# A change to a kernel

A Trainium2 kernel in Tile. Each change is traced through the code before it is run; then its result is given, and at the end why.

## The inputs

The reference program's inputs, by name, type and shape:

~~~text
x: float32 [4, 512, 256]
ctx_1024: float32 [4, 1024, 256]
mask_BxSxS2_bf1: bool [4, 512, 1024]
L0_xattn_w_sim: float32 [768]
L0_xattn_b_sim: float32 [1]
L0_xattn_W_qv: float32 [1024, 256]
L0_xattn_b_qv: float32 [256]
L0_ffn_gate_w: float32 [12, 256]
L0_ffn_expert_bias: float32 [12]
L0_ffn_w1: float32 [8, 512, 256]
L0_ffn_w2: float32 [8, 256, 512]
L1_xattn_Wq: float32 [256, 256]
L1_xattn_Wkv: float32 [256, 512]
L1_xattn_Wo: float32 [256, 256]
L1_ffn_Wg: float32 [256, 8]
L1_ffn_alpha: float32 [8]
L1_ffn_ln_w: float32 [8, 256]
L1_ffn_ln_b: float32 [8, 256]
L1_ffn_fc1_w: float32 [8, 256, 1024]
L1_ffn_fc1_b: float32 [8, 1024]
L1_ffn_fc2_w: float32 [8, 1024, 256]
L1_ffn_fc2_b: float32 [8, 256]
~~~

## The kernel

This version passes the check below.

~~~python
from contextlib import ExitStack
import concourse.bass as bass
import concourse.tile as tile
from concourse import mybir
from concourse.masks import make_identity, make_upper_triangular
from concourse._compat import with_exitstack
F32 = mybir.dt.float32
BF16 = mybir.dt.bfloat16
I32 = mybir.dt.int32
U8 = mybir.dt.uint8
AF = mybir.ActivationFunctionType
ALU = mybir.AluOpType
AX = mybir.AxisListType
PSUM = bass.MemoryType.PSUM
P = 128
NB = 4
S = 512
NT = S // P
M = 1024
NJ = M // P
D = 256
NC = D // P
NH = 4
HD = 64
EX = 8
ET0 = 12
FF0 = 512
FF1 = 1024
EPS = 1e-5
REGION = NB * S
ROW = D + 2
TILES = NB * S * 2 // P + EX - 1
RING = 3
W1ROW = NC * FF1 + 2 * NC + FF1 // P
ATT_SCALE = 0.125
MASKED = 3.0e38
LEAST = -1.0e38
TAKEN = -3.0e38
GROUPS = ((28, 32), (35, 37))
@with_exitstack
def two_layers(ctx: ExitStack, tc: tile.TileContext, io, out):
    nc = tc.nc
    const = ctx.enter_context(tc.tile_pool(name="const", bufs=1))
    res = ctx.enter_context(tc.tile_pool(name="res", bufs=1))
    k8 = ctx.enter_context(tc.tile_pool(name="k8", bufs=6))
    big = ctx.enter_context(tc.tile_pool(name="big", bufs=2))
    k4 = ctx.enter_context(tc.tile_pool(name="k4", bufs=12))
    sm = ctx.enter_context(tc.tile_pool(name="sm", bufs=4))
    ps_s = ctx.enter_context(tc.tile_pool(name="ps_s", bufs=2, space=PSUM))
    ps_t = ctx.enter_context(tc.tile_pool(name="ps_t", bufs=2, space=PSUM))
    ps_m = ctx.enter_context(tc.tile_pool(name="ps_m", bufs=2, space=PSUM))
    dram = ctx.enter_context(tc.tile_pool(name="dram", bufs=1, space=bass.MemoryType.DRAM))
    def t8(shape, name, dt=F32):
        return k8.tile(shape, dt, tag="k8", name=name)
    def t4(shape, name, dt=F32):
        return k4.tile(shape, dt, tag="k4", name=name)
    def tbig(name):
        return big.tile([P, NJ, S], F32, tag="big", name=name)
    def tsmall(shape, tag, dt=F32):
        return sm.tile(shape, dt, tag=tag, name=tag, bufs=2 if tag[:3] in ("rt_", "tp_", "tt_") else None)
    def score_ps(name):
        return ps_s.tile([P, 2, 512], F32, tag="s", name=name)
    def tr_ps(name):
        return ps_t.tile([P, 512], F32, tag="t", name=name)
    def mm_ps(name):
        return ps_m.tile([P, 512], F32, tag="m", name=name)
    ident = const.tile([P, P], F32, tag="ident", name="ident")
    make_identity(nc, ident)
    ones = const.tile([P, P], F32, tag="ones", name="ones")
    nc.gpsimd.memset(ones, 1.0)
    eps = const.tile([P, 1], F32, tag="eps", name="eps")
    nc.gpsimd.memset(eps, EPS)
    desc_i = const.tile([P, ET0], I32, tag="desc_i", name="desc_i")
    nc.gpsimd.iota(desc_i, [[-1, ET0]], base=ET0, channel_multiplier=0)
    desc = const.tile([P, ET0], F32, tag="desc", name="desc")
    nc.gpsimd.tensor_copy(desc, desc_i)
    before = const.tile([P, P], F32, tag="before", name="before")
    make_upper_triangular(nc, before, 1.0, diag=False)
    token_i = const.tile([P, NB * NT + 1], I32, tag="token_i", name="token_i")
    nc.gpsimd.iota(token_i, [[P, NB * NT + 1]], base=0, channel_multiplier=1)
    token = const.tile([P, NB * NT + 1], F32, tag="token", name="token")
    nc.gpsimd.tensor_copy(token, token_i)
    spare = token[:, NB * NT : NB * NT + 1]
    spare_neg = const.tile([P, 1], F32, tag="spare_neg", name="spare_neg")
    nc.gpsimd.tensor_scalar(spare_neg, spare, -1.0, None, ALU.mult)
    base_i = const.tile([P, ET0], I32, tag="base_i", name="base_i")
    nc.gpsimd.iota(base_i, [[REGION, ET0]], base=0, channel_multiplier=0)
    base = const.tile([P, ET0], F32, tag="base", name="base")
    nc.gpsimd.tensor_copy(base, base_i)
    tile_i = const.tile([P, TILES], I32, tag="tile_i", name="tile_i")
    nc.gpsimd.iota(tile_i, [[1, TILES]], base=0, channel_multiplier=0)
    tile_f = const.tile([P, TILES], F32, tag="tile_f", name="tile_f")
    nc.gpsimd.tensor_copy(tile_f, tile_i)
    rows = dram.tile([EX * REGION, ROW], F32, tag="rows", name="rows")
    acc = dram.tile([NB * S + P, D], F32, tag="acc", name="acc")
    ys = dram.tile([2 * NB * S, D], F32, tag="ys", name="ys")
    zeros = t4([P, ROW], "zeros")
    nc.gpsimd.memset(zeros, 0.0)
    nc.gpsimd.dma_start(out=acc[NB * S :, :], in_=zeros[:, 0:D])
    def after(a, b, why):
        info = mybir.DependencyInfo(mybir.DependencyClass.Sync, mybir.DependencyReason.DATA)
        tc.add_manual_dep(a.ins, b.ins.name, info, reason=why)
    def small(name, shape, src, queue=nc.sync):
        t = const.tile(shape, F32, tag=name, name=name)
        queue.dma_start(out=t, in_=src)
        return t
    nc.scalar.activation(const.tile([P, 1], F32, tag="root", name="root"), eps, AF.Sqrt, bias=eps)
    x = []
    ctxT = []
    ctxn = {}
    def load_ctxn(b):
        t = t8([P, NJ, D], f"ctxn_{b}")
        nc.sync.dma_start(out=t, in_=io["ctx"][b].rearrange("(j p) d -> p j d", p=P))
        ctxn[b] = t
    def load_x(b):
        t = res.tile([P, NT, D], F32, tag=f"x{b}", name=f"x_{b}")
        nc.sync.dma_start(out=t, in_=io["x"][b].rearrange("(t p) d -> p t d", p=P))
        x.append(t)
    def load_ctxT(b):
        t = res.tile([P, NC, M], F32, tag=f"ctxT{b}", name=f"ctxT_{b}")
        ctxT.append(t)
        return nc.sync.dma_start(out=t, in_=io["ctxT"][b].rearrange("(c p) m -> p c m", p=P))
    load_x(0)
    wsim = small("wsim", [P, 3, NC], io["w_sim"], nc.scalar)
    bsim = small("bsim", [P, 1], io["b_sim"].partition_broadcast(P), nc.scalar)
    bqv = small("bqv", [P, D], io["b_qv"].partition_broadcast(P), nc.gpsimd)
    wsim_row = small("wsim_row", [P, D], io["w_sim_row"].partition_broadcast(P), nc.gpsimd)
    load_ctxT(0)
    load_x(1)
    load_ctxn(0)
    wqv = t8([P, 8, D], "wqv")
    nc.sync.dma_start(out=wqv, in_=io["W_qv"].rearrange("(k p) d -> p k d", p=P))
    load_ctxT(1)
    for b in range(2, NB):
        load_x(b)
        last_load = load_ctxT(b)
    gate_w = small("gate_w", [P, NC, ET0], io["gate_wT"].rearrange("(c p) e -> p c e", p=P))
    gate_b = small("gate_b", [ET0, 1], io["expert_bias"])
    wg = small("wg", [P, NC, EX], io["Wg"].rearrange("(c p) e -> p c e", p=P))
    alpha = small("alpha", [P, EX], io["alpha"].partition_broadcast(P))
    fc2b = small("fc2b", [EX, D], io["fc2_b"])
    wq = small("wq", [P, NC, D], io["Wq"].rearrange("(c p) n -> p c n", p=P))
    wkv = small("wkv", [P, NC, 2 * D], io["Wkv"].rearrange("(c p) n -> p c n", p=P))
    wo = small("wo", [P, NC, D], io["Wo"].rearrange("(c p) n -> p c n", p=P))
    fills = []
    for e in range(EX):
        i = nc.gpsimd.dma_start(
            out=rows[e * REGION : (e + 1) * REGION, :].rearrange("(p k) r -> p k r", p=P),
            in_=zeros.unsqueeze(1).to_broadcast([P, REGION // P, ROW]),
        )
        after(i, last_load, "the first loads go before")
        fills.append(i)
    ys_fill = nc.gpsimd.dma_start(
        out=ys[:, :].rearrange("(p k) d -> p k d", p=P),
        in_=zeros[:, 0:D].unsqueeze(1).to_broadcast([P, 2 * NB * S // P, D]),
    )
    after(ys_fill, last_load, "the first loads go before")
    def layernorm(src, name):
        st = tsmall([P, NT, 6], "ln_st")
        mv = tsmall([P, NT, 2], "ln_mv")
        for t in range(NT):
            nc.vector.bn_stats(out=st[:, t, :], in_=src[:, t, :])
            nc.vector.bn_aggr(out=mv[:, t, :], in_=st[:, t, :])
        sd = tsmall([P, NT], "ln_sd")
        nc.scalar.activation(sd, mv[:, :, 1], AF.Sqrt, bias=eps)
        rs = tsmall([P, NT], "ln_rs")
        nc.vector.reciprocal(rs, sd)
        dst = t4([P, NT, D], name)
        for t in range(NT):
            nc.vector.tensor_scalar(
                dst[:, t, :], src[:, t, :], mv[:, t, 0:1], rs[:, t : t + 1], ALU.subtract, ALU.mult
            )
        return dst
    def transposed(src, name):
        for c in range(NC):
            pt = tr_ps(f"{name}_{c}")
            for t in range(NT):
                nc.tensor.transpose(pt[:, bass.ts(t, P)], src[:, t, bass.ts(c, P)], ident)
            yield c, pt
    def to_sbuf(dst, src, name):
        for c, pt in transposed(src, name):
            if c % 2 == 0:
                nc.vector.tensor_copy(dst[:, c, :], pt)
            else:
                nc.scalar.copy(dst[:, c, :], pt)
        return dst
    def softmax_exp(dst, src, scale, negmax):
        tot = tsmall([P, 1], "sx_tot")
        nc.scalar.activation(dst, src, AF.Exp, bias=negmax, scale=scale, accum_out=tot)
        rt = tsmall([P, 1], "sx_rt")
        nc.vector.reciprocal(rt, tot)
        nc.vector.tensor_scalar(dst, dst, rt, None, ALU.mult)
    def turn_probs(dst, p, t, name):
        for g in range(2):
            pt = tr_ps(f"{name}_{g}")
            for j in range(4):
                nc.tensor.transpose(pt[:, bass.ts(j, P)], p[:, bass.ts(4 * g + j, P)], ident)
            d = dst[:, 4 * g : 4 * g + 4, bass.ts(t, P)]
            s = pt.rearrange("p (j n) -> p j n", n=P)
            if g == 0:
                nc.vector.tensor_copy(d, s)
            else:
                nc.scalar.copy(d, s)
    def sim_prep(b):
        xn = layernorm(x[b], f"xn0_{b}")
        eT = t4([P, NC, S], f"eT_{b}")
        qT = t4([P, NC, S], f"q0T_{b}")
        for c, pt in transposed(xn, f"eTp_{b}"):
            nc.vector.tensor_copy(eT[:, c, :], pt)
            nc.vector.tensor_scalar(
                qT[:, c, :], eT[:, c, :], wsim[:, 2, c : c + 1], wsim[:, 1, c : c + 1], ALU.mult, ALU.add
            )
        negmax = tsmall([P, NT], "s0_negmax")
        r = tsmall([P, NT], "s0_r")
        for t in range(NT):
            junk = t4([P, D], f"junk_{b}_{t}")
            nc.vector.tensor_tensor_reduce(
                junk, xn[:, t, :], wsim_row, 1.0, 0.0, ALU.mult, ALU.add, r[:, t : t + 1]
            )
        nc.gpsimd.tensor_tensor(x[b], x[b], bqv.unsqueeze(1).to_broadcast([P, NT, D]), ALU.add)
        return dict(b=b, xn=xn, eT=eT, qT=qT, negmax=negmax, r=r)
    def sim_scores(st, t):
        b = st["b"]
        sp = score_ps(f"s0_{b}_{t}")
        for c in range(NC):
            for h in range(2):
                nc.tensor.matmul(
                    sp[:, h, :], st["qT"][:, c, bass.ts(t, P)], ctxT[b][:, c, bass.ts(h, 512)],
                    start=(c == 0), stop=(c == NC - 1),
                )
        spf = sp.rearrange("p h n -> p (h n)")
        nm = st["negmax"][:, t : t + 1]
        nc.vector.tensor_reduce(nm, spf, AX.X, ALU.max, negate=True)
        p = t4([P, M], f"p0_{b}_{t}")
        softmax_exp(p, spf, 1.0, nm)
        return p
    def sim_finish(st):
        b, xn, eT, aT = st["b"], st["xn"], st["eT"], st["aT"]
        mx = tsmall([P, NT], "b0_mx")
        nc.vector.scalar_tensor_tensor(mx, st["r"], bsim, st["negmax"], ALU.add, ALU.subtract)
        m1 = tsmall([P, 1], "b0_m1")
        nc.vector.tensor_reduce(m1, mx, AX.X, ALU.max)
        gp = tr_ps(f"g0_{b}")
        nc.tensor.transpose(gp[0:1, 0:P], m1, ident)
        g = tsmall([1, 1], "b0_g")
        nc.vector.tensor_reduce(g, gp[0:1, 0:P], AX.X, ALU.max, negate=True)
        hq = t4([P, NC, S], f"hqT_{b}")
        eh = t4([P, NC, S], f"ehT_{b}")
        def attend(c):
            op = mm_ps(f"hq_{b}_{c}")
            for j in range(NJ):
                nc.tensor.matmul(
                    op, ctxn[b][:, j, bass.ts(c, P)], aT[:, j, :], start=(j == 0), stop=(j == NJ - 1)
                )
            nc.scalar.copy(hq[:, c, :], op)
            nc.vector.tensor_tensor(eh[:, c, :], op, eT[:, c, :], ALU.mult)
        attend(0)
        yield
        bp = tr_ps(f"gb0_{b}")
        nc.tensor.matmul(bp[:, 0:1], ones[0:1, :], g, start=True, stop=True)
        gb = tsmall([P, 1], "b0_gb")
        nc.vector.tensor_copy(gb, bp[:, 0:1])
        eb = tsmall([P, NT], "b0_eb")
        es = tsmall([P, 1], "b0_es")
        nc.scalar.activation(eb, mx, AF.Exp, bias=gb, accum_out=es)
        attend(1)
        yield
        hp = tr_ps(f"hc0_{b}")
        nc.tensor.matmul(hp[0:1, D : D + 1], es, ones[:, 0:1], start=True, stop=True)
        for t in range(NT):
            nc.tensor.matmul(
                hp[0:1, 0:D], eb[:, t : t + 1], xn[:, t, :], start=(t == 0), stop=(t == NT - 1)
            )
        rt = tsmall([1, 1], "b0_rt")
        nc.vector.reciprocal(rt, hp[0:1, D : D + 1])
        hr = sm.tile([1, D], F32, tag="b0_hr", name=f"b0_hr_{b}", bufs=1)
        nc.vector.tensor_scalar(hr, hp[0:1, 0:D], rt, None, ALU.mult)
        ops = {}
        def products(t, k, last):
            if not last:
                ops[t] = mm_ps(f"hcq_{b}_{t}")[:, 0:D]
            op = ops[t]
            for c in range(NC):
                for i, (l, w) in enumerate(k):
                    nc.tensor.matmul(
                        op, l[:, c, bass.ts(t, P)], w(c), start=(not last and c == 0 and i == 0),
                        stop=(last and c == NC - 1),
                    )
        late = [(hq, lambda c: wqv[:, 2 + c, :]), (eh, lambda c: wqv[:, 4 + c, :])]
        for t in range(2):
            products(t, late, False)
        yield
        hp = tr_ps(f"hcc0_{b}")
        for c in range(NC):
            nc.tensor.matmul(hp[:, c : c + 1], hr[:, bass.ts(c, P)], ones[0:1, 0:1], start=True, stop=True)
        hc = tsmall([P, NC], "b0_hc")
        nc.vector.tensor_copy(hc, hp[:, 0:NC])
        weff = sm.tile([P, NC, D], F32, tag="weff", name=f"weff_{b}", bufs=1)
        for c in range(NC):
            nc.vector.scalar_tensor_tensor(
                weff[:, c, :], wqv[:, 6 + c, :], hc[:, c : c + 1], wqv[:, c, :], ALU.mult, ALU.add
            )
        for t in range(NT):
            if t >= 2:
                products(t, late, False)
            products(t, [(eT, lambda c: weff[:, c, :])], True)
            nc.vector.tensor_tensor(x[b][:, t, :], ops[t], x[b][:, t, :], ALU.add)
        yield
    def layer0_attention():
        st, ps, routes = {0: sim_prep(0)}, {}, []
        def scores(b, t):
            ps[t] = sim_scores(st[b], t)
        def turns(b, t):
            if t == 0:
                st[b]["aT"] = tbig(f"a0T_{b}")
            turn_probs(st[b]["aT"], ps.pop(t), t, f"a0t_{b}_{t}")
        load_ctxn(1)
        scores(0, 0)
        scores(0, 1)
        turns(0, 0)
        scores(0, 2)
        turns(0, 1)
        scores(0, 3)
        st[1] = sim_prep(1)
        turns(0, 2)
        turns(0, 3)
        for b in range(NB):
            more = b + 1 < NB
            fin = sim_finish(st[b])
            next(fin)
            if more:
                scores(b + 1, 0)
            if routes:
                next(routes[-1])
            next(fin)
            if more:
                scores(b + 1, 1)
            next(fin)
            if more:
                turns(b + 1, 0)
            next(fin)
            r = route_steps(L0, b)
            routes.append(r)
            next(r)
            if more:
                scores(b + 1, 2)
                turns(b + 1, 1)
                scores(b + 1, 3)
                if b + 2 < NB:
                    load_ctxn(b + 2)
                    st[b + 2] = sim_prep(b + 2)
                turns(b + 1, 2)
                next(r)
                next(r)
                turns(b + 1, 3)
                next(r)
        return r
    def ctx_room(k, shape, name):
        return res.tile(shape, F32, tag=f"ctxT{k}", name=name)
    def mha_kv(b):
        kT = ctx_room(0, [P, NC, M], "kT_2") if b == 2 else t8([P, NC, M], f"kT_{b}")
        for n in range(NC):
            for h in range(2):
                op = mm_ps(f"k_{b}_{n}_{h}")
                for c in range(NC):
                    nc.tensor.matmul(
                        op, wkv[:, c, bass.ts(n, P)], ctxT[b][:, c, bass.ts(h, 512)],
                        start=(c == 0), stop=(c == NC - 1),
                    )
                if h == 0:
                    nc.scalar.copy(kT[:, n, bass.ts(h, 512)], op)
                else:
                    nc.vector.tensor_copy(kT[:, n, bass.ts(h, 512)], op)
        v = ctx_room(1, [P, NJ, D], "v_2") if b == 2 else t8([P, NJ, D], f"v_{b}")
        for g in range(NJ // 2):
            op = mm_ps(f"v_{b}_{g}")
            for k in range(2):
                for c in range(NC):
                    nc.tensor.matmul(
                        op[:, bass.ts(k, D)], ctxT[b][:, c, bass.ts(2 * g + k, P)], wkv[:, c, D : 2 * D],
                        start=(c == 0), stop=(c == NC - 1),
                    )
            d = v[:, 2 * g : 2 * g + 2, :].rearrange("p j n -> p (j n)")
            if g % 2 == 0:
                nc.vector.tensor_copy(d, op)
            else:
                nc.scalar.copy(d, op)
        return dict(b=b, kT=kT, v=v)
    def mha_q(st):
        b = st["b"]
        mask = t4([P, NT, M], f"mask_{b}", U8)
        nc.gpsimd.dma_start(out=mask, in_=io["mask"][b].rearrange("(t p) m -> p t m", p=P))
        xn = layernorm(x[b], f"xn2_{b}")
        yield
        xT = to_sbuf(t4([P, NC, S], f"xn2T_{b}"), xn, f"xn2Tp_{b}")
        yield
        qT = t4([P, NC, S], f"q2T_{b}")
        for n in range(NC):
            op = mm_ps(f"q_{b}_{n}")
            for c in range(NC):
                nc.tensor.matmul(
                    op, wq[:, c, bass.ts(n, P)], xT[:, c, :], start=(c == 0), stop=(c == NC - 1)
                )
            if n == 0:
                nc.vector.tensor_copy(qT[:, n, :], op)
            else:
                nc.scalar.copy(qT[:, n, :], op)
        st.update(qT=qT, mask=mask)
        yield
    def mha_scores(st, n, t):
        b = st["b"]
        if n == 0:
            if t == 0:
                st["mbias"] = t8([P, NT, M], f"mbias_{b}", BF16)
            nc.vector.tensor_scalar(
                st["mbias"][:, t, :], st["mask"][:, t, :], 1.0, MASKED, ALU.subtract, ALU.mult
            )
        sps = [score_ps(f"s2_{b}_{n}_{t}_{r}") for r in range(2)]
        for k in range(2):
            for r in range(2):
                at = slice(r * HD, r * HD + HD)
                nc.tensor.matmul(
                    sps[r][:, k, :], st["qT"][at, n, bass.ts(t, P)], st["kT"][at, n, bass.ts(k, 512)],
                    start=True, stop=True,
                )
        ps = []
        tot = sm.tile([P, 2], F32, tag="s2_tot", name=f"s2_tot_{b}_{n}_{t}", bufs=6)
        for r in range(2):
            p = t4([P, M], f"p2_{b}_{n}_{t}_{r}")
            nm = tsmall([P, 1], "s2_nm")
            nc.vector.tensor_tensor_reduce(
                p, sps[r].rearrange("p h n -> p (h n)"), st["mbias"][:, t, :],
                -ATT_SCALE, -ATT_SCALE * LEAST, ALU.add, ALU.min, nm,
            )
            nc.scalar.activation(p, p, AF.Exp, bias=nm, scale=-1.0, accum_out=tot[:, r : r + 1])
            ps.append(p)
        nc.vector.reciprocal(tot, tot)
        return ps, tot
    def mha_turn(aT, p, name, ev):
        for g in range(2):
            pt = tr_ps(f"{name}_{g}")
            for j in range(4):
                nc.tensor.transpose(pt[:, bass.ts(j, P)], p[:, bass.ts(4 * g + j, P)], ident)
            d = aT[:, 512 * g : 512 * g + 512]
            if ev + g == 0:
                nc.vector.tensor_copy(d, pt)
            else:
                nc.scalar.copy(d, pt)
    def mha_turns(st, n, t, ps):
        b = st["b"]
        aT = tbig(f"a2T_{b}_{n}_{t}").rearrange("p (r k) s -> p r (k s)", r=2)
        for r, p in enumerate(ps):
            yield aT
            mha_turn(aT[:, r, :], p, f"a2t_{b}_{n}_{t}_{r}", r)
        yield
    def mha_values(st, n, t, aT, tot):
        b = st["b"]
        op2 = mm_ps(f"o_{b}_{n}_{t}")
        op = op2[:, 0:P]
        rs = sm.tile([P, 2, HD], F32, tag="s2_rs", name=f"s2_rs_{b}_{n}_{t}", bufs=3)
        nc.gpsimd.tensor_copy(rs, tot.unsqueeze(2).to_broadcast([P, 2, HD]))
        for j in range(NJ):
            for r in range(2):
                nc.tensor.matmul(
                    op[r * HD : r * HD + HD, :], st["v"][:, j, bass.ts(2 * n + r, HD)], aT[:, r, bass.ts(j, P)],
                    start=(j == 0), stop=(j == NJ - 1),
                )
        if n == 0:
            st["oT"] = sm.tile([P, NC, P], F32, tag="oT", name=f"oT_{b}_{t}", bufs=1)
        nc.tensor.transpose(op2[:, P : 2 * P], rs.rearrange("p r h -> p (r h)"), ident)
        rT = sm.tile([P, P], F32, tag="s2_rT", name=f"s2_rT_{b}_{n}_{t}", bufs=2)
        nc.scalar.copy(rT, op2[:, P : 2 * P])
        nc.vector.tensor_tensor(st["oT"][:, n, :], op, rT, ALU.mult)
    def mha_out(st, t):
        b = st["b"]
        op = mm_ps(f"wo_{b}_{t}")[:, 0:D]
        for c in range(NC):
            nc.tensor.matmul(op, st["oT"][:, c, :], wo[:, c, :], start=(c == 0), stop=(c == NC - 1))
        nc.vector.tensor_tensor(x[b][:, t, :], op, x[b][:, t, :], ALU.add)
    def layer1_attention(sts):
        units = []
        for _ in mha_q(sts[0]):
            pass
        for b in range(NB):
            units += [(b, t, n) for t in range(NT) for n in range(NC)]
        ps, aTs = {}, {}
        route, queries = None, None
        for i in range(len(units) + 4):
            if i < len(units):
                b, t, n = units[i]
                ps[i] = mha_scores(sts[b], n, t)
            if 0 <= i - 2 < len(units):
                b, t, n = units[i - 2]
                turns = mha_turns(sts[b], n, t, ps[i - 2][0])
                aTs[i - 2] = next(turns)
                next(turns)
            if 0 <= i - 4 < len(units):
                b, t, n = units[i - 4]
                if n == NC - 1:
                    mha_out(sts[b], t)
            if 0 <= i - 3 < len(units):
                b, t, n = units[i - 3]
                mha_values(sts[b], n, t, aTs.pop(i - 3), ps.pop(i - 3)[1])
            if route:
                next(route, None)
            if queries:
                next(queries, None)
            if 0 <= i - 2 < len(units):
                next(turns)
            b = i // (2 * NT) + 1
            if b < NB and i % (2 * NT) == 2:
                queries = mha_q(sts[b] if b in sts else sts.setdefault(b, mha_kv(b)))
                next(queries)
            b, k = divmod(i - 11, 2 * NT)
            if k == 0 and 0 <= b < NB:
                route = route_steps(L1, b)
                next(route)
        for _ in route:
            pass
    def top2(lg, ne, pick):
        shape = [P, NT, ne]
        by_e = desc[:, ET0 - ne :].unsqueeze(1).to_broadcast(shape)
        def over(v):
            return v.unsqueeze(2).to_broadcast(shape)
        m = []
        l = lg
        for k in range(2):
            mk = tsmall([P, NT], f"tp_m{k}")
            nc.vector.tensor_reduce(mk, l, AX.X, ALU.max)
            o = pick[:, k]
            nc.vector.tensor_tensor(o, l, over(mk), ALU.is_equal)
            nc.vector.tensor_tensor(o, o, by_e, ALU.mult)
            at = tsmall([P, NT], f"tp_at{k}")
            nc.vector.tensor_reduce(at, o, AX.X, ALU.max)
            nc.vector.tensor_tensor(o, o, over(at), ALU.is_equal)
            m.append(mk)
            if k == 0:
                l = tsmall(shape, "tp_l")
                nc.vector.scalar_tensor_tensor(l, o, TAKEN, lg, ALU.mult, ALU.add)
        d = tsmall([P, NT], "tp_d")
        nc.vector.tensor_tensor(d, m[1], m[0], ALU.subtract)
        e = tsmall([P, NT], "tp_e")
        nc.scalar.activation(e, d, AF.Exp)
        den = tsmall([P, NT], "tp_den")
        nc.vector.tensor_scalar(den, e, 1.0, None, ALU.add)
        w = tsmall([P, 2, NT], "tp_w")
        nc.vector.reciprocal(w[:, 0], den)
        nc.vector.tensor_tensor(w[:, 1], e, w[:, 0], ALU.mult)
        return w
    class Layer:
        def __init__(self, n, ne, nf, w, bias):
            self.n, self.ne, self.nf, self.w, self.bias = n, ne, nf, w, bias
            self.run = []
            self.state = {}
    L0 = Layer(0, ET0, FF0 // P, gate_w, gate_b)
    L1 = Layer(1, EX, FF1 // P, wg, None)
    scatters, row_loads, y_stores = [], [], []
    def route_norm(L, b):
        st = tsmall([P, NT, 6], "ln_st")
        mv = tsmall([P, NT, 2], "ln_mv")
        for t in range(NT):
            nc.vector.bn_stats(out=st[:, t, :], in_=x[b][:, t, :])
            nc.vector.bn_aggr(out=mv[:, t, :], in_=st[:, t, :])
        sd = tsmall([P, NT], "ln_sd")
        nc.scalar.activation(sd, mv[:, :, 1], AF.Sqrt, bias=eps)
        rs = tsmall([P, NT], "ln_rs")
        nc.vector.reciprocal(rs, sd)
        buf = t8([P, 2, NT, ROW], f"rowbuf{L.n}_{b}")
        if L.n == 0:
            xn = buf[:, 0, :, 0:D]
        else:
            xn = t4([P, NT, D], f"xn3_{b}")
            v2 = tsmall([P, NT], "rt_v2")
            nc.vector.tensor_tensor(v2, mv[:, :, 1], rs, ALU.mult)
            nc.vector.tensor_tensor(v2, v2, rs, ALU.mult)
            sd2 = tsmall([P, NT], "rt_sd2")
            nc.scalar.activation(sd2, v2, AF.Sqrt, bias=eps)
            rz = tsmall([P, NT], "rt_rz")
            nc.vector.reciprocal(rz, sd2)
        for t in range(NT):
            nc.vector.tensor_scalar(
                xn[:, t, :], x[b][:, t, :], mv[:, t, 0:1], rs[:, t : t + 1], ALU.subtract, ALU.mult
            )
        for k in range(2):
            for t in range(NT):
                if L.n == 1:
                    nc.gpsimd.tensor_scalar(buf[:, k, t, 0:D], xn[:, t, :], rz[:, t : t + 1], None, ALU.mult)
                elif k == 1:
                    nc.gpsimd.tensor_copy(buf[:, 1, t, 0:D], xn[:, t, :])
            at = token[:, b * NT : (b + 1) * NT]
            if L.n == 0 and k == 1:
                nc.gpsimd.tensor_scalar(buf[:, k, :, D], at, float(NB * S), None, ALU.add)
            else:
                nc.gpsimd.tensor_copy(buf[:, k, :, D], at)
        L.state[b] = dict(xn=xn, buf=buf)
    def route_steps(L, b):
        ne = L.ne
        route_norm(L, b)
        yield
        if L.n == 1:
            yield
        xT = to_sbuf(t4([P, NC, S], f"xn{L.n}rT_{b}"), L.state[b]["xn"], f"xn{L.n}rTp_{b}")
        yield
        lt_ps = mm_ps(f"lgT{L.n}_{b}")[0:ne, :]
        for c in range(NC):
            nc.tensor.matmul(lt_ps, L.w[:, c, :], xT[:, c, :], start=(c == 0), stop=(c == NC - 1))
        lt = t4([ET0, S], f"lgTs{L.n}_{b}")[0:ne, :]
        if L.bias is not None:
            nc.vector.tensor_scalar(lt, lt_ps, L.bias, None, ALU.add)
        else:
            nc.vector.tensor_copy(lt, lt_ps)
        yield
        lgp = mm_ps(f"lg{L.n}_{b}")[:, 0 : NT * ne].rearrange("p (t e) -> p t e", e=ne)
        for t in range(NT):
            nc.tensor.transpose(lgp[:, t, :], lt[:, bass.ts(t, P)], ident[0:ne, 0:ne])
        lg = tsmall([P, NT, ne], "rt_lg")
        nc.vector.tensor_copy(lg, lgp)
        st = L.state.pop(b)
        buf, xn = st["buf"], st["xn"]
        shape = [P, 2, NT, ne]
        pick = tsmall(shape, "rt_pick")
        w = top2(lg, ne, pick)
        cnt = tsmall([P, NT, ne], "rt_cnt")
        nc.vector.tensor_tensor(cnt, pick[:, 0], pick[:, 1], ALU.add)
        yield
        if L.n == 1:
            yield
        pp = mm_ps(f"pos{L.n}_{b}")
        at_ps = pp[:, 0 : NT * ne].rearrange("p (t e) -> p t e", e=ne)
        tot = pp[:, NT * ne : 2 * NT * ne].rearrange("p (t e) -> p t e", e=ne)
        nc.tensor.matmul(at_ps, before, cnt, start=True, stop=True)
        nc.tensor.matmul(tot, ones, cnt, start=True, stop=True)
        r = const.tile([P, NT + 1, ne], F32, tag=f"run{L.n}{b}", name=f"run{L.n}_{b}")
        nc.vector.tensor_copy(r[:, 0, :], L.run[b - 1] if b else base[:, 0:ne])
        for t in range(NT):
            nc.vector.tensor_tensor(r[:, t + 1, :], tot[:, t, :], r[:, t, :], ALU.add)
        L.run.append(r[:, NT, :])
        at = tsmall([P, NT, ne], "rt_atp")
        nc.vector.tensor_tensor(at, at_ps, r[:, 0:NT, :], ALU.add)
        tmp = tsmall(shape, "rt_tmp")
        nc.vector.tensor_tensor(tmp, pick, at.unsqueeze(1).to_broadcast(shape), ALU.mult)
        pos = tsmall([P, 2, NT], "rt_pos")
        nc.vector.tensor_reduce(pos, tmp, AX.X, ALU.add)
        pos_i = tsmall([P, 2, NT], "rt_posi", I32)
        nc.vector.tensor_copy(pos_i, pos)
        wk = tsmall([P, 2, NT], "rt_wk")
        if L.n == 0:
            nc.vector.tensor_copy(buf[:, :, :, D + 1], w)
            nc.vector.tensor_reduce(wk, pick[:, :, :, EX:], AX.X, ALU.add)
            nc.vector.tensor_tensor(wk, wk, w, ALU.mult)
            wz = tsmall([P, NT], "rt_wz")
            nc.vector.tensor_tensor(wz, wk[:, 0], wk[:, 1], ALU.add)
        else:
            al = alpha.unsqueeze(1).unsqueeze(1).to_broadcast(shape)
            tmp2 = tsmall(shape, "rt_tmp2")
            nc.vector.tensor_tensor(tmp2, pick, al, ALU.mult)
            nc.vector.tensor_reduce(wk, tmp2, AX.X, ALU.add)
            nc.vector.tensor_tensor(wk, wk, w, ALU.mult)
            nc.vector.tensor_copy(buf[:, :, :, D + 1], wk)
        for k in range(2):
            for t in range(NT):
                i = nc.gpsimd.indirect_dma_start(
                    out=rows[:, :],
                    out_offset=bass.IndirectOffsetOnAxis(ap=pos_i[:, k, t : t + 1], axis=0),
                    in_=buf[:, k, t, :], in_offset=None,
                    bounds_check=EX * REGION - 1, oob_is_err=False,
                )
                if scatters:
                    tc.declare_no_dep(i.ins, group="rows", reason="no two tokens have the same row")
                for f in fills + row_loads:
                    after(i, f, "the rows are filled, and those of the other layer read, before")
                tc.add_to_no_dep_group("rows", i.ins)
                scatters.append(i)
        if L.n == 0:
            for t in range(NT):
                xs = x[b][:, t, :]
                nc.vector.scalar_tensor_tensor(xs, xn[:, t, :], wz[:, t : t + 1], xs, ALU.mult, ALU.add)
            yield
            return
        nc.vector.tensor_tensor(pick, pick, wk.unsqueeze(3).to_broadcast(shape), ALU.mult)
        comb = tsmall([P, NT, EX], "rt_comb")
        nc.vector.tensor_tensor(comb, pick[:, 0], pick[:, 1], ALU.add)
        yield
        cp = tr_ps(f"cT_{b}")
        for k in range(NT):
            nc.tensor.transpose(cp[0:EX, bass.ts(k, P)], comb[:, k, :], ident)
        cT = t4([EX, S], f"combT_{b}")
        nc.scalar.copy(cT, cp[0:EX, :])
        yield
        for k in range(0, NT, 2):
            op = mm_ps(f"b2_{b}_{k}")
            for j in range(2):
                nc.tensor.matmul(
                    op[:, bass.ts(j, D)], cT[:, bass.ts(k + j, P)], fc2b, start=True, stop=True
                )
            xs = x[b][:, k : k + 2, :]
            nc.vector.tensor_tensor(xs, op.rearrange("p (j d) -> p j d", d=D), xs, ALU.add)
        nc.sync.dma_start(out=acc[b * S : (b + 1) * S, :].rearrange("(t p) d -> p t d", p=P), in_=x[b])
        yield
    def tile_table(L):
        lim = L.run[NB - 1][:, 0:EX]
        big_shape = [P, TILES, EX]
        n = tsmall([P, EX], "tt_n")
        nc.vector.tensor_tensor(n, lim, base[:, 0:EX], ALU.subtract)
        nc.vector.tensor_scalar(n, n, float(P - 1), None, ALU.add)
        n_i = tsmall([P, EX], "tt_ni", I32)
        nc.vector.tensor_copy(n_i, n)
        nc.vector.tensor_scalar(n_i, n_i, 7, None, ALU.logical_shift_right)
        nt = tsmall([P, EX], "tt_nt")
        nc.vector.tensor_copy(nt, n_i)
        c = tsmall([P, EX], "tt_c")
        nc.vector.tensor_copy(c[:, 0:1], nt[:, 0:1])
        for e in range(1, EX):
            nc.vector.tensor_tensor(c[:, e : e + 1], c[:, e - 1 : e], nt[:, e : e + 1], ALU.add)
        past = t4(big_shape, f"tt_past{L.n}")
        nc.vector.tensor_tensor(
            past, c.unsqueeze(1).to_broadcast(big_shape), tile_f.unsqueeze(2).to_broadcast(big_shape), ALU.is_le
        )
        ef = const.tile([P, TILES], F32, tag="tt_ef", name=f"tt_ef{L.n}")
        nc.vector.tensor_reduce(ef, past, AX.X, ALU.add)
        nc.vector.tensor_scalar(ef, ef, float(EX - 1), None, ALU.min)
        step = tsmall([P, EX], "tt_step")
        nc.vector.tensor_scalar(step, nt, float(-P), float(REGION), ALU.mult, ALU.add)
        tmp = t4(big_shape, f"tt_tmp{L.n}")
        nc.vector.tensor_tensor(tmp, past, step.unsqueeze(1).to_broadcast(big_shape), ALU.mult)
        off = const.tile([P, TILES], F32, tag="tt_off", name=f"tt_off{L.n}")
        nc.vector.tensor_reduce(off, tmp, AX.X, ALU.add)
        nc.vector.scalar_tensor_tensor(off, tile_f, float(P), off, ALU.mult, ALU.add)
        tab = const.tile([P, 3, TILES], I32, tag="tab", name=f"tab{L.n}")
        nc.vector.tensor_copy(tab[:, 0, :], ef)
        nc.vector.tensor_scalar(tab[:, 1, :], off, float(EX * REGION - P), None, ALU.min)
        nc.vector.tensor_scalar(tab[:, 2, 0:RING], ef[:, 0:RING], 0.0, None, ALU.not_equal)
        nc.vector.tensor_tensor(tab[:, 2, RING:], ef[:, RING:], ef[:, 0 : TILES - RING], ALU.not_equal)
        dl = tsmall([P, EX], "tt_dl")
        nc.vector.tensor_tensor(dl[:, 0 : EX - 1], lim[:, 1:], lim[:, 0 : EX - 1], ALU.subtract)
        nc.vector.tensor_scalar(dl[:, EX - 1 :], lim[:, EX - 1 :], -1.0, None, ALU.mult)
        nc.vector.tensor_tensor(tmp, past, dl.unsqueeze(1).to_broadcast(big_shape), ALU.mult)
        left = const.tile([P, TILES], F32, tag="tt_left", name=f"tt_left{L.n}")
        nc.vector.tensor_reduce(left, tmp, AX.X, ALU.add)
        nc.vector.tensor_tensor(left, left, off, ALU.subtract)
        nc.vector.tensor_scalar(left, left, lim[:, 0:1], None, ALU.add)
        valid = const.tile([P, TILES], F32, tag="tt_valid", name=f"tt_valid{L.n}")
        nc.vector.tensor_scalar(valid, left, token[:, 0:1], None, ALU.is_gt)
        aside = const.tile([P, TILES], F32, tag="tt_aside", name=f"tt_aside{L.n}")
        if L.n == 0:
            past_ys = float(2 * NB * S)
            nc.vector.tensor_scalar(aside, valid, -past_ys, past_ys, ALU.mult, ALU.add)
        else:
            nc.vector.tensor_scalar(aside, valid, spare_neg, spare, ALU.mult, ALU.add)
        total = const.tile([1, 1], I32, tag="tt_total", name=f"tt_total{L.n}")
        nc.vector.tensor_copy(total, c[0:1, EX - 1 :])
        return tab, valid, aside, total
    def ring_slots(L):
        slots = []
        if L.n == 0:
            for s in range(RING):
                if s % 2 == 0:
                    t = tbig(f"w0s_{s}").rearrange("p (h w) n -> p h (w n)", w=2)
                h = 2 * (s % 2)
                slots.append((t[:, h, :], t[:, h + 1, :]))
        else:
            for s in range(RING):
                w1 = res.tile([P, W1ROW], F32, tag=f"ctxT{s}", name=f"w1s_{s}")
                w2 = t8([P, FF1 // P * D], f"w2s_{s}")
                slots.append((w1, w2))
        for s in range(RING):
            for part in range(2):
                ring_load(L, slots[s], part, slice(0, 1))
        return slots
    def ring_load(L, slot, part, e, **kw):
        src = io[f"w{part + 1}p{L.n}"][e].rearrange("a p f -> p (a f)")
        nc.sync.dma_start(out=slot[part], in_=src, **kw)
    def moe(L, slots):
        nf, n = L.nf, L.n
        ff = nf * P
        tab, valid, aside, total = tile_table(L)
        rts, tos, hTs, aTs, regs = {}, {}, {}, {}, {}
        def reg(k, i, hi):
            return nc.values_load(
                tab[0:1, k, i : i + 1], engines=[mybir.EngineType.SP], min_val=0, max_val=hi,
                skip_runtime_bounds_check_because="the table is clamped to this range where it is made",
            )
        def load_rows(i):
            rt = t4([P, ROW], f"row{n}_{i}")
            ld = nc.sync.dma_start(out=rt, in_=rows[bass.ds(reg(1, i, EX * REGION - P), P), :])
            for sc in scatters:
                after(ld, sc, "a tile's rows come from any of them")
            row_loads.append(ld)
            rts[i] = rt
        def load_w(i, part):
            if part == 0:
                regs[i] = (reg(0, i, EX - 1), reg(2, i, 1))
            e, chg = regs[i]
            ring_load(L, slots[i % RING], part, bass.ds(e, 1), cond=chg, bounds_check="skip_entire_dma")
        def turn(i):
            w1 = slots[i % RING][0]
            to = sm.tile([P, 1], I32, tag="to", name=f"to{n}_{i}", bufs=6)
            nc.vector.scalar_tensor_tensor(
                to, rts[i][:, D : D + 1], valid[:, i : i + 1], aside[:, i : i + 1], ALU.mult, ALU.add
            )
            tos[i] = to
            pt = tr_ps(f"ht{n}_{i}")
            hT = t4([P, NC, P], f"hT{n}_{i}")
            for c in range(NC):
                nc.tensor.transpose(pt[:, bass.ts(c, P)], rts[i][:, bass.ts(c, P)], ident)
            if n == 0:
                nc.vector.tensor_copy(hT.rearrange("p c n -> p (c n)"), pt[:, 0:D])
            else:
                for c in range(NC):
                    at = NC * ff + c
                    nc.vector.tensor_scalar(
                        hT[:, c, :], pt[:, bass.ts(c, P)], w1[:, at : at + 1], w1[:, at + NC : at + NC + 1],
                        ALU.mult, ALU.add,
                    )
            hTs[i] = hT
        def up(i):
            w1 = slots[i % RING][0]
            hT = hTs.pop(i)
            hp = score_ps(f"hp{n}_{i}")
            aT = t4([P, nf, P], f"aT{n}_{i}") if n == 0 else tbig(f"aT{n}_{i}")[:, :, 0:P]
            for f in range(nf):
                o = hp[:, f // 4, bass.ts(f % 4, P)]
                for c in range(NC):
                    nc.tensor.matmul(
                        o, w1[:, c * ff + f * P : c * ff + f * P + P], hT[:, c, :],
                        start=(c == 0), stop=(c == NC - 1),
                    )
            if n == 0:
                nc.scalar.activation(aT.rearrange("p f n -> p (f n)"), hp[:, 0, :], AF.Silu)
            else:
                for f in range(nf):
                    at = NC * ff + 2 * NC + f
                    nc.scalar.activation(
                        aT[:, f, :], hp[:, f // 4, bass.ts(f % 4, P)], AF.Gelu_apprx_tanh, bias=w1[:, at : at + 1]
                    )
            aTs[i] = aT
        def down(i):
            w2 = slots[i % RING][1]
            aT = aTs.pop(i)
            rt = rts.pop(i)
            to = tos.pop(i)
            op = mm_ps(f"y{n}_{i}")[:, 0:D]
            for f in range(nf):
                nc.tensor.matmul(
                    op, aT[:, f, :], w2[:, f * D : f * D + D], start=(f == 0), stop=(f == nf - 1)
                )
            y = t4([P, D], f"yw{n}_{i}")
            nc.vector.tensor_scalar(y, op, rt[:, D + 1 : D + 2], None, ALU.mult)
            where = bass.IndirectOffsetOnAxis(ap=to[:, 0:1], axis=0)
            if n == 0:
                st = nc.gpsimd.indirect_dma_start(
                    out=ys[:, :], out_offset=where, in_=y, in_offset=None,
                    bounds_check=2 * NB * S - 1, oob_is_err=False,
                )
                if y_stores:
                    tc.declare_no_dep(st.ins, group="ys", reason="no two tiles have the same row")
                    after(st, ys_fill, "the rows are filled before")
                tc.add_to_no_dep_group("ys", st.ins)
                y_stores.append(st)
            else:
                nc.gpsimd.indirect_dma_start(
                    out=acc[:, :], out_offset=where, in_=y, in_offset=None,
                    bounds_check=NB * S + P - 1, oob_is_err=True, compute_op=ALU.add,
                )
        def run(lo, hi, at=None):
            for i in range(lo, min(lo + 2, hi)):
                load_rows(i)
            for i in range(lo, min(lo + RING, hi)):
                for part in range(2):
                    load_w(i, part)
            turn(lo)
            for i in range(lo, hi + 1):
                if i < hi:
                    if i + 2 < hi:
                        load_rows(i + 2)
                    up(i)
                    if i + RING < hi:
                        load_w(i + RING, 0)
                    if i + 1 < hi:
                        turn(i + 1)
                if i > lo:
                    down(i - 1)
                    if i - 1 + RING < hi:
                        load_w(i - 1 + RING, 1)
                if i == at:
                    used.append(
                        nc.values_load(
                            total[0:1, 0:1], engines=None, min_val=0, max_val=TILES,
                            skip_runtime_bounds_check_because="at most TILES: one tile of each expert is not full",
                        )
                    )
        def rest(k):
            if k == len(GROUPS[n]):
                return
            lo = GROUPS[n][k]
            with tc.If(used[0] > lo):
                run(lo, GROUPS[n][k + 1] if k + 1 < len(GROUPS[n]) else TILES)
                rest(k + 1)
        used = []
        run(0, GROUPS[n][0], 8)
        rest(0)
    def layer0_experts(route):
        slots = ring_slots(L0)
        sts = {0: mha_kv(0)}
        for _ in route:
            pass
        sts[1] = mha_kv(1)
        moe(L0, slots)
        sts[2] = mha_kv(2)
        for b in range(NB):
            y = t8([P, 2, NT, D], f"yb_{b}")
            for k in range(2):
                at = (k * NB + b) * S
                ld = nc.sync.dma_start(out=y[:, k], in_=ys[at : at + S, :].rearrange("(t p) d -> p t d", p=P))
                for i in y_stores:
                    after(ld, i, "a token's rows come from any of them")
            for k in range(2):
                nc.vector.tensor_tensor(x[b], y[:, k], x[b], ALU.add)
        return sts
    def layer1_experts():
        moe(L1, ring_slots(L1))
        nc.sync.dma_start(
            out=out.rearrange("b s d -> (b s) d").rearrange("(q r) d -> q (r d)", q=16),
            in_=acc[0 : NB * S, :].rearrange("(q r) d -> q (r d)", q=16),
        )
    with tc.manual_schedule(engines={mybir.EngineType.PE}):
        route = layer0_attention()
        with tc.manual_schedule(engines={mybir.EngineType.SP}):
            sts = layer0_experts(route)
        layer1_attention(sts)
        with tc.manual_schedule(engines={mybir.EngineType.SP}):
            layer1_experts()
def _layouts(i):
    import numpy as np
    def a(name):
        return np.asarray(i[name])
    def cols(v):
        v = v.reshape(*v.shape[:-1], v.shape[-1] // P, P)
        return np.moveaxis(v, -1, 0)
    def chunks(v):
        e, r, n = v.shape
        return v.reshape(e, r // P, P, n).transpose(0, 2, 1, 3).reshape(e, P, r // P * n)
    ctx = a("ctx_1024")
    return {
        "x": a("x"),
        "ctx": ctx,
        "ctxT": ctx.transpose(0, 2, 1),
        "mask": a("mask_BxSxS2_bf1").view(np.uint8),
        "w_sim": cols(a("L0_xattn_w_sim").reshape(3, D)),
        "b_sim": a("L0_xattn_b_sim"),
        "W_qv": a("L0_xattn_W_qv"),
        "b_qv": a("L0_xattn_b_qv"),
        "w_sim_row": a("L0_xattn_w_sim")[0:D],
        "gate_wT": a("L0_ffn_gate_w").T,
        "expert_bias": a("L0_ffn_expert_bias").reshape(ET0, 1),
        "w1p0": chunks(a("L0_ffn_w1").transpose(0, 2, 1)),
        "w2p0": chunks(a("L0_ffn_w2").transpose(0, 2, 1)),
        "Wq": a("L1_xattn_Wq"),
        "Wkv": a("L1_xattn_Wkv"),
        "Wo": a("L1_xattn_Wo"),
        "Wg": a("L1_ffn_Wg"),
        "alpha": a("L1_ffn_alpha"),
        "w1p1": np.concatenate(
            [
                chunks(a("L1_ffn_fc1_w")),
                chunks(a("L1_ffn_ln_w")[:, :, None]),
                chunks(a("L1_ffn_ln_b")[:, :, None]),
                chunks(a("L1_ffn_fc1_b")[:, :, None]),
            ],
            axis=2,
        ),
        "w2p1": chunks(a("L1_ffn_fc2_w")),
        "fc2_b": a("L1_ffn_fc2_b"),
    }
def kernel(**inputs):
    import numpy as np
    import concourse.bacc as bacc
    from concourse.bass_utils import run_bass_kernel_spmd
    nc = bacc.Bacc("TRN2", target_bir_lowering=False, num_devices=1)
    arrays, io = {}, {}
    for name, v in _layouts(inputs).items():
        v = np.ascontiguousarray(v)
        arrays[f"in_{name}"] = v
        io[name] = nc.dram_tensor(f"in_{name}", v.shape, mybir.dt.from_np(v.dtype), kind="ExternalInput").ap()
    out = nc.dram_tensor("out", (NB, S, D), F32, kind="ExternalOutput").ap()
    with tile.TileContext(nc) as tc:
        two_layers(tc, io, out)
    r = run_bass_kernel_spmd(nc, [arrays], core_ids=[0])
    return r.results[0]["out"]
~~~

## The check

Each version is built for the chip and then run in the instruction-level simulator with its race detector on. The run must end, and the outputs must be finite and agree with the reference within bounds. A version can fail by a data race, a semaphore race, a deadlock, NaN or inf, wrong values, a read of memory that it has not written, or a refusal by the build. The simulator fills memory that was never written with NaN and refuses most reads of bytes that still belong to an earlier tile. Tile gives a tile its slot at its first write; tiles of one tag take their slots in the order in which the code first writes them, while other ready work may be reordered; a deadlock over slots is found when the kernel is built.

## Change 1, to the kernel above

~~~diff
--- before.py
+++ after.py
@@ -201,8 +201,10 @@
                 nc.vector.tensor_copy(d, s)
             else:
                 nc.scalar.copy(d, s)
-    def sim_prep(b):
-        xn = layernorm(x[b], f"xn0_{b}")
+    def sim_norm(b):
+        return dict(b=b, xn=layernorm(x[b], f"xn0_{b}"))
+    def sim_prep(st):
+        b, xn = st["b"], st["xn"]
         eT = t4([P, NC, S], f"eT_{b}")
         qT = t4([P, NC, S], f"q0T_{b}")
         for c, pt in transposed(xn, f"eTp_{b}"):
@@ -210,15 +212,17 @@
             nc.vector.tensor_scalar(
                 qT[:, c, :], eT[:, c, :], wsim[:, 2, c : c + 1], wsim[:, 1, c : c + 1], ALU.mult, ALU.add
             )
-        negmax = tsmall([P, NT], "s0_negmax")
+        nc.gpsimd.tensor_tensor(x[b], x[b], bqv.unsqueeze(1).to_broadcast([P, NT, D]), ALU.add)
+        st.update(eT=eT, qT=qT, negmax=tsmall([P, NT], "s0_negmax"))
+    def sim_rows(st):
+        b, xn = st["b"], st["xn"]
         r = tsmall([P, NT], "s0_r")
         for t in range(NT):
             junk = t4([P, D], f"junk_{b}_{t}")
             nc.vector.tensor_tensor_reduce(
                 junk, xn[:, t, :], wsim_row, 1.0, 0.0, ALU.mult, ALU.add, r[:, t : t + 1]
             )
-        nc.gpsimd.tensor_tensor(x[b], x[b], bqv.unsqueeze(1).to_broadcast([P, NT, D]), ALU.add)
-        return dict(b=b, xn=xn, eT=eT, qT=qT, negmax=negmax, r=r)
+        st["r"] = r
     def sim_scores(st, t):
         b = st["b"]
         sp = score_ps(f"s0_{b}_{t}")
@@ -307,54 +311,63 @@
             nc.vector.tensor_tensor(x[b][:, t, :], ops[t], x[b][:, t, :], ALU.add)
         yield
     def layer0_attention():
-        st, ps, routes = {0: sim_prep(0)}, {}, []
+        st, ps = {0: sim_norm(0)}, {}
         def scores(b, t):
             ps[t] = sim_scores(st[b], t)
         def turns(b, t):
             if t == 0:
                 st[b]["aT"] = tbig(f"a0T_{b}")
             turn_probs(st[b]["aT"], ps.pop(t), t, f"a0t_{b}_{t}")
+        def step():
+            if route is not None:
+                next(route)
+        sim_prep(st[0])
+        st[1] = sim_norm(1)
         load_ctxn(1)
         scores(0, 0)
         scores(0, 1)
+        sim_rows(st[0])
         turns(0, 0)
         scores(0, 2)
         turns(0, 1)
         scores(0, 3)
-        st[1] = sim_prep(1)
+        sim_prep(st[1])
         turns(0, 2)
         turns(0, 3)
+        route = None
         for b in range(NB):
             more = b + 1 < NB
             fin = sim_finish(st[b])
             next(fin)
+            if b + 2 < NB:
+                st[b + 2] = sim_norm(b + 2)
+            step()
             if more:
                 scores(b + 1, 0)
-            if routes:
-                next(routes[-1])
             next(fin)
+            step()
             if more:
                 scores(b + 1, 1)
             next(fin)
             if more:
                 turns(b + 1, 0)
             next(fin)
-            r = route_steps(L0, b)
-            routes.append(r)
-            next(r)
+            step()
             if more:
+                sim_rows(st[b + 1])
                 scores(b + 1, 2)
                 turns(b + 1, 1)
                 scores(b + 1, 3)
                 if b + 2 < NB:
                     load_ctxn(b + 2)
-                    st[b + 2] = sim_prep(b + 2)
+                    sim_prep(st[b + 2])
+            step()
+            if more:
                 turns(b + 1, 2)
-                next(r)
-                next(r)
                 turns(b + 1, 3)
-                next(r)
-        return r
+            route = route_steps(L0, b)
+            next(route)
+        return route
     def ctx_room(k, shape, name):
         return res.tile(shape, F32, tag=f"ctxT{k}", name=name)
     def mha_kv(b):
@@ -370,7 +383,7 @@
                 if h == 0:
                     nc.scalar.copy(kT[:, n, bass.ts(h, 512)], op)
                 else:
-                    nc.vector.tensor_copy(kT[:, n, bass.ts(h, 512)], op)
+                    copied = nc.vector.tensor_copy(kT[:, n, bass.ts(h, 512)], op)
         v = ctx_room(1, [P, NJ, D], "v_2") if b == 2 else t8([P, NJ, D], f"v_{b}")
         for g in range(NJ // 2):
             op = mm_ps(f"v_{b}_{g}")
@@ -385,7 +398,7 @@
                 nc.vector.tensor_copy(d, op)
             else:
                 nc.scalar.copy(d, op)
-        return dict(b=b, kT=kT, v=v)
+        return dict(b=b, kT=kT, v=v, copied=copied)
     def mha_q(st):
         b = st["b"]
         mask = t4([P, NT, M], f"mask_{b}", U8)
@@ -477,14 +490,14 @@
         for c in range(NC):
             nc.tensor.matmul(op, st["oT"][:, c, :], wo[:, c, :], start=(c == 0), stop=(c == NC - 1))
         nc.vector.tensor_tensor(x[b][:, t, :], op, x[b][:, t, :], ALU.add)
-    def layer1_attention(sts):
+    def layer1_attention(sts, queries):
         units = []
-        for _ in mha_q(sts[0]):
+        for _ in queries:
             pass
         for b in range(NB):
             units += [(b, t, n) for t in range(NT) for n in range(NC)]
         ps, aTs = {}, {}
-        route, queries = None, None
+        route = None
         for i in range(len(units) + 4):
             if i < len(units):
                 b, t, n = units[i]
@@ -915,8 +928,13 @@
                 for i in y_stores:
                     after(ld, i, "a token's rows come from any of them")
             for k in range(2):
-                nc.vector.tensor_tensor(x[b], y[:, k], x[b], ALU.add)
-        return sts
+                engine = nc.vector if b < 2 else nc.gpsimd
+                i = engine.tensor_tensor(x[b], y[:, k], x[b], ALU.add)
+                after(i, sts[2]["copied"], "the copies of the keys are not held up by a transfer")
+            if b == 0:
+                queries = mha_q(sts[0])
+                next(queries)
+        return sts, queries
     def layer1_experts():
         moe(L1, ring_slots(L1))
         nc.sync.dma_start(
@@ -926,8 +944,8 @@
     with tc.manual_schedule(engines={mybir.EngineType.PE}):
         route = layer0_attention()
         with tc.manual_schedule(engines={mybir.EngineType.SP}):
-            sts = layer0_experts(route)
-        layer1_attention(sts)
+            sts, queries = layer0_experts(route)
+        layer1_attention(sts, queries)
         with tc.manual_schedule(engines={mybir.EngineType.SP}):
             layer1_experts()
 def _layouts(i):
~~~

### Trace

1. Hunks in the diff's order.
 - `sim_prep` is split into `sim_norm` (layernorm, tag k4 plus the `ln_*` tags), `sim_prep(st)` (`eT`, `qT`, the `bqv` add on `x[b]`, the `negmax` handle) and `sim_rows` (the `r` sums and the `junk` tiles).
 - `layer0_attention` is reordered: norms come earlier, row sums later. The route generator of batch b starts at the end of trip b and takes its other four steps in trip b+1. Tags k4 (12), k8 (6), big (2), and PSUM s, t, m (2 each).
 - `mha_kv` returns `copied`, its last key copy on VectorE.
 - `layer1_attention` takes a generator that is already started.
 - `layer0_experts` moves the adds of b = 2, 3 to GpSimd, adds a dependency on `copied`, and starts `mha_q(sts[0])` inside the loop.
 - The caller passes `queries` through.

2. Names and producers in the split. `sim_finish` reads `st["r"]`, `negmax`, `xn`, `eT`, `aT`. For batch 0 the order is `sim_norm(0)`, `sim_prep(st[0])`, scores 0 and 1, `sim_rows(st[0])`, all before the loop. For batch 1: norm and prep come before the loop, and `sim_rows(st[1])` in trip 0 after the fourth `next(fin)`. For batch 2: norm in trip 0 after the first `next(fin)`, prep in trip 0, rows in trip 1. For batch 3: norm and prep in trip 1, rows in trip 2. Each precedes `sim_finish` of its batch. `negmax` columns 0 to 3 are written by the four `sim_scores` calls, also earlier. All names are present.

3. Is `x[b]` altered before its layernorm has read it? `nc.gpsimd.tensor_tensor(x[b], x[b], bqv...)` stands in `sim_prep`, and `sim_norm` of the same batch always precedes it. `sim_rows` reads `xn`, not `x[b]`, so running it after the add does not change `r`. The tracked read-then-write orders the pair. Final residual adds in `sim_finish` come later still. No value changes.

4. Count of generator steps. For layer 0, `route_steps` yields after the norm, after `xT`, after `lt`, after `cnt`, and after the `x` update: five. The two `if L.n == 1: yield` lines do not apply. `next(route)` at the end of trip b is step 1. In trip b+1, `step()` stands after the first, second and fourth `next(fin)` and after the prep block: steps 2 to 5. There is no sixth call, so no StopIteration. In trip 0 `route` is None. In trip 3 the steps are outside `if more`, so batch 2 finishes. Batch 3 has step 1 and is returned, and `for _ in route` in `layer0_experts` finishes it. `step` closes over the local `route`, first called after `route = None`.
 `L.run` is appended in step 5 in the order 0, 1, 2, 3, as `L.run[b - 1]` needs.

5. PSUM tag m with two slots. The third part of `sim_finish` leaves `ops[0]` and `ops[1]` open across its yield. Does a `step()` ask for an m tile there? Between the third and fourth `next(fin)` stands only `turns(b + 1, 0)`, which uses tag t. Step 3 (`lt_ps`) lies between the second and third, when `attend(1)` has been read out. Steps 4 and 5 (`lgp`, `pp`) follow the fourth, which read all `ops`. In the fourth part, `ops[2]` is first written after `ops[0]` has been added into `x`. Tag m has no cycle.

6. Tags s and t. Each score tile is read by its max and its exp inside `sim_scores`. In `sim_finish`, `gp`, `bp` and both `hp` tiles are consumed before the next yield. `to_sbuf` in step 2 takes t tiles one at a time and copies each out. Two slots suffice.

7. Tag k4, twelve slots, live tiles in code order at the fullest trip, b = 1.
 - At entry: `xn1, eT1, xn2, eT2, qT2` = 5. `qT1` ended with scores(1,3), and the batch 1 probabilities with turns(1,3).
 - First part of finish: `hq1, eh1` = 7.
 - `sim_norm(3)`: 8. Step 2 `xT`: 9. scores(2,0): 10.
 - Step 3 ends `xT` before `lt` is first written: 10. scores(2,1): 11.
 - Third part ends `xn1`: 10. turns(2,0) ends one probability tile: 9. Fourth part ends `eT1, hq1, eh1`: 6. Step 4 ends `lt`: 5.
 - Then a junk tile at a time, `p22`, `p23`, `eT3`, `qT3` stay below the peak.
 The peak is 11 of 12. In trip 0 there is no `xT` or `lt`. `zeros` may linger, but its readers are the early DMA into `acc` and the fills, and the fills wait only for `last_load`, and that load writes a `res` tile with a slot of its own. As every slot is freed by instructions earlier in the code, code order itself, including the PE order fixed by `manual_schedule`, is a schedule that can proceed.

8. Tags k8 and big. k8 order is `ctxn_0, wqv, ctxn_1, ctxn_2, rowbuf0_0, ctxn_3, rowbuf0_1, ...`. In trip 1 the live ones are `wqv, ctxn_1` (to the second part), `ctxn_2, rowbuf0_0, ctxn_3` and, at the end, `rowbuf0_1`: at most 5 at a time. At the end, `wqv` is dead, and `rowbuf0_3, kT_0, v_0` fit, then `kT_1, v_1`. Tag big holds `a0T_b` until `attend(1)`, and `a0T_{b+1}` is first written after that. No shortage.

9. Small tags. `rt_*` and `tp_*` have two slots. `pick`, `w` and `cnt` live from step 4 to step 5 of one route, and the next route's step 4 comes a trip later. `b0_hr` and `weff` have one slot each and are consumed within one `sim_finish`. `s0_r`, with four, has at most two live. `ln_*` tiles end inside their function; the new calls interleave whole functions only.

10. The rowbuf. `L.state[b]` for layer 0 holds `buf` and `xn`, a view of it. It is filled in step 1, and `L.state.pop(b)` happens in step 4. Columns D+1 are written in step 5 before the scatters. Step 1 reads `x[b]` after the fourth `next(fin)` of that batch, so after its attention result was added, as in the older order.

11. `copied`. `for n` and `for h` always run h = 1, so the name is bound. `sts[2] = mha_kv(2)` precedes the loop. `after(i, sts[2]["copied"], ...)` points from a later add to an earlier copy. Could this close a cycle with the k8 slots of `yb_b`? The copy needs the m bank, `wkv`, `ctxT[2]` and room `ctxT0`, none of which waits on `yb`. k8 then holds `kT_0, v_0, kT_1, v_1` plus two `yb` tiles; `yb_2` waits for the adds of `yb_0`, earlier in SP order too. No cycle.

12. GpSimd adds. Operands are `y[:, k]` and `x[b]`, both SBUF fp32 of shape [128, 4, 256], a form the `bqv` add already has. The Trainium skill (GPSIMD Engine Reference) warns that consecutive Pool instructions do not order the eight cores. Here each add reads only partitions its own core wrote, and the tracked dependency on `x[b]` stays besides. The k = 1 add reads the sum of k = 0 in full. No PSUM operand appears.

13. `mha_q(sts[0])` starts after both adds of b = 0, so `layernorm(x[0])` has the complete residual. Its `mask_0` and `xn2_0` are k4 tiles with all MoE tiles already dead in code order. The loop's adds for b = 1 to 3 take no k4. `for _ in queries` then does the transposes and sets `qT` and `mask` before `mha_scores`. The inner variable `i` is rebound, with no later use of the older value. Batches 1 to 3 start their queries in `layer1_attention`, after their adds in code order.

14. Weighing. No missing producer, slot cycle or illegal operand was found. The riskiest new access is the open pair `ops[0], ops[1]` around the moved route steps, closed by `turns(b + 1, 0)` being the only code there; next is the k4 peak, 11 of 12. The arithmetic is the same per element. The forecast is a pass.

Verdict before the run: it passes the check (chance of passing: 90 in 100).

### Result

The version passed the check.

## Why change 1 passed

A near version deadlocked:

~~~text
DeadlockException: Deadlock detected!
Tile lg0_0_740 (needed by I-741, InstMatmult from kernel.py::628) is waiting for a slot of tag 'm' of pool 'ps_m' (bufs=2); all of that tag's slots are held by hcq_1_0_730, hcq_1_1_735.
If the tiles on a line above must be live at the same time, raise bufs= for their tag or give some of them another tag.
  line 1004, in kernel: with tile.TileContext(nc) as tc:
~~~

From that version to this one:

~~~diff
--- before.py
+++ after.py
@@ -350,8 +350,8 @@
                 scores(b + 1, 1)
             next(fin)
-            step()
             if more:
                 turns(b + 1, 0)
             next(fin)
+            step()
             if more:
                 sim_rows(st[b + 1])
~~~

The easiest place to break was PSUM tag `m`, which has two slots (`ps_m`, `bufs=2`). The third part of `sim_finish` runs `products(t, late, False)` for t = 0 and 1. Those two `mm_ps` tiles, `hcq_{b}_0` and `hcq_{b}_1`, stay open across its yield until the fourth part accumulates the last product and adds `ops[t]` into `x[b]`.

In the near version the third `step()` of a trip stands between those parts. That call is the route's fourth step, whose first PE work is the transposes into `mm_ps(f"lg{L.n}_{b}")`. PE order is fixed by `manual_schedule`, so the last matmuls into the `hcq` tiles, which the adds that release them wait for, come after an instruction that needs a third slot. The message names this: `lg0_0_740` waits for tag `m`, all held by `hcq_1_0_730` and `hcq_1_1_735`, which is trip b = 1 running batch 0's route.

In the passing version `step()` follows the fourth `next(fin)`. By then every `ops[t]` has its reader earlier in the code, and only `turns(b + 1, 0)`, which uses tag `t`, stands in the gap. The rule, that a tile waits until a slot of its tag is released, is in the message; the ordering comes from the code.

On a chip. No chip run of this version is shown, and a pass in the simulator leaves that open.

The trace in hindsight. The forecast was right. Step 5 decided it: it named `ops[0]` and `ops[1]` open across the yield and found only `turns(b + 1, 0)` in the gap, with `lgp` and `pp` after the fourth part. The near version's message confirms that hazard.

Step 7's peak of 11 of 12 recounts correctly, as do the five yields of step 4 and the six k8 tiles of step 11.

Step 12 is false in "each add reads only partitions its own core wrote": `y[:, k]` comes from a DMA, and the first add's `x[b]` was last written by VectorE. Only the second add reads a GpSimd result, on the same partitions.

The pass settles the slot doubts of steps 5 to 8 and 11.

To carry over. When generator steps are interleaved under a fixed PE order, list the PSUM tiles each one leaves open at its yield, and check that no step placed in that gap takes another slot of the same full tag.
